# A change to a kernel

A Trainium2 kernel in raw Bass. Each change is traced through the code before it is run; then its result is given, and at the end why.

## The inputs

From the reference program:

~~~python
kernel_name = 'mk_seq_preln_d1_jaxref_r4_6215c9'
~~~

The reference program's inputs, by name, type and shape:

~~~text
L0_attn_x: float32 [8, 1024, 256]
L0_attn_in_proj_w: float32 [1024, 256]
L0_attn_conv_w: float32 [512, 512, 4]
L0_attn_conv_b: float32 [512]
L0_attn_dt_w: float32 [512, 512]
L0_attn_dt_b: float32 [512]
L0_attn_A_log: float32 [512, 16]
L0_attn_D: float32 [512]
L0_attn_B_w: float32 [16, 512]
L0_attn_C_w: float32 [16, 512]
L0_attn_out_w: float32 [256, 512]
L0_ffn_gate_w: float32 [8, 256]
L0_ffn_w_gate: float32 [8, 256, 352]
L0_ffn_w_up: float32 [8, 256, 352]
L0_ffn_w_down: float32 [8, 352, 256]
L0_ffn_sw_gate: float32 [256, 352]
L0_ffn_sw_up: float32 [256, 352]
L0_ffn_sw_down: float32 [352, 256]
L0_ffn_shared_gate_w: float32 [1, 256]
~~~

## The kernel

This version passes the check below. Parts that the changes do not touch are left out, as marked.

~~~python
from contextlib import ExitStack
import concourse.bass as bass
from concourse import mybir
F32 = mybir.dt.float32
F32R = mybir.dt.float32r
I32 = mybir.dt.int32
U32 = mybir.dt.uint32
ALU = mybir.AluOpType
ACT = mybir.ActivationFunctionType
AX = mybir.AxisListType
BATCH, SEQ, DM = 8, 1024, 256
DI, NS, TAPS = 512, 16, 4
EXPERTS, HID = 8, 352
TOK = BATCH * SEQ
P = 128
TC = 256
CHUNKS = TOK // TC
PER_SEQ = SEQ // TC
NT = TC // P
KM = DM // P
KD = DI // P
# ... lines 22 to 26 left out
TILE = TC
# ... lines 28 to 31 left out
HALO = TAPS - 1
NEAR = 4
PIECES = NS // NEAR
THRING = 2 * HB
VRING = 8
RING = 4
# ... lines 38 to 40 left out
BY_POOL = [0, 2, 4, 6, 8, 10, 12]
# ... lines 42 to 44 left out
CLIP_EXP = 0.006737946999085467
EVACS, PROJ_USES, POST_USES = 4, 8, 6
HEAD = 1
class Chunk:
    def __init__(self, quad, pos):
        self.quad, self.pos = quad, pos
        self.par = pos % 2
        self.pair = quad * 2 + pos // 2
        self.index = quad * 4 + pos
    def plus(self, n):
        k = self.pos + n
        return Chunk(self.quad + k // 4, k % 4)
    def fixed(self):
        return isinstance(self.index, int)
def wait(eng, sem, value):
    if not isinstance(value, int) or value > 0:
        eng.wait_ge(sem, value)
# ... lines 62 to 64 left out
def pool_products(n):
    return sum(1 for m in BY_POOL if m < n)
# ... lines 67 to 70 left out
def build(nc, x, wx, wconv, wz, wdt, wbc, wout, conv_b, dt_b, d_skip, a_log, wgate, wgu, wd, out):
# ... lines 72 to 74 left out
    b_scratch = nc.dram_tensor("b_scratch", [2, 2 * NS, TC], F32, kind="Internal").ap()
    ctx = ExitStack()
    with ctx:
        def sb(name, shape, dt=F32):
            return ctx.enter_context(nc.sbuf_tensor(name, shape, dt))
        def sem(name):
            return ctx.enter_context(nc.semaphore(name))
        w_gu = sb("w_gu", [P, KM, 2 * HID])
        w_dn = sb("w_dn", [P, HB, DM])
        w_conv = [sb(f"w_conv{i}", [P, TAPS, KM, DI], F32R) for i in range(2)]
        w_z = [sb(f"w_z{i}", [P, KM, DI], F32R) for i in range(2)]
        w_dt = sb("w_dt", [P, KD, DI])
        w_bc = sb("w_bc", [P, KD, 2 * NS])
        w_out = sb("w_out", [P, KD, DM])
        w_rt = sb("w_rt", [P, KM, FFNS])
        ident = sb("ident", [P, P])
        diag_d = sb("diag_d", [P, KD, P])
        vec = sb("vec", [P, 3, KD])
# ... lines 93 to 98 stand in the diff
        ones = sb("ones", [P, P])
        zeros = sb("zeros", [P, NT, ROW])
        step_i = sb("step_i", [P, TILES], I32)
        step_f = sb("step_f", [P, TILES])
        eps_col = sb("eps_col", [P, 1])
        neg_half = sb("neg_half", [P, NT])
        iota_i = sb("iota_i", [P, EXPERTS], I32)
        half_b = sb("half_b", [P, KD])
        two_col = sb("two_col", [P, 1])
        chunk_col = sb("chunk_col", [P, 1])
        minus_one = sb("minus_one", [P, NT])
# ... lines 110 to 117 left out
        p_shift = sb("p_shift", [P, NT])
        xnT = [sb(f"xnT{i}", [P, KM, HALO + TC], F32R) for i in range(2)]
        uT = [sb(f"uT{i}", [P, KD, TC]) for i in range(2)]
        b_row = sb("b_row", [2 * NS, TC])
        dtu = sb("dtu", [P, KD, TC])
        zs = [sb(f"zs{i}", [P, NT, DI]) for i in range(2)]
        y_tok = sb("y_tok", [P, NT, DI])
        b_all = [sb(f"b_all{i}", [P, NEAR, TC]) for i in range(2)]
        c_all = [sb(f"c_all{i}", [P, NEAR, TC]) for i in range(PIECES)]
        room = sb("room", [P, VRING + RING + 2, KD, TC])
        v = [room[:, i, :, :] for i in range(VRING)]
# ... lines 129 to 134 stand in the diff
        o_mv = sb("o_mv", [P, NT, 2])
        o_var = sb("o_var", [P, NT])
        o_rstd = sb("o_rstd", [P, NT])
        o_shift = sb("o_shift", [P, NT])
        xn2 = [sb(f"xn2_{i}", [P, NT, ROW]) for i in range(2)]
        xn2T = sb("xn2T", [P, KM, TC])
        lg = sb("lg", [P, NT, FFNS])
        top = sb("top", [P, NT, 8])
        top_i = sb("top_i", [P, NT, 8], U32)
        r_exp = sb("r_exp", [P, 2, NT])
# ... lines 145 to 163 left out
        assert max(2 * sum(k * n for _, k, n in parts), KD * (TAPS * DI + DM) + KM * DI) <= (VRING + RING + 2) * KD * TC
        late = room[:, :, :, :].rearrange("p r b t -> p (r b t)")
# ... lines 166 to 176 left out
        raw_z = late[:, KD * (TAPS * DI + DM):KD * (TAPS * DI + DM) + KM * DI].rearrange("p (k i) -> p k i", k=KM)
        raw_conv = late[:, 0:KD * TAPS * DI].rearrange("p (m t j) -> p m t j", m=KD, t=TAPS)
        raw_x = late[:, KD * TAPS * DI:KD * (TAPS * DI + DM)].rearrange("p (m i) -> p m i", m=KD)
        ids = [sb(f"ids{i}", [P, NT], U32) for i in range(4)]
        wts = [sb(f"wts{i}", [P, NT]) for i in range(4)]
        hid = sb("hid", [P, THRING, TC])
# ... lines 183 to 193 left out
        tap_loaded = [sem(f"tap_loaded{t}") for t in range(TAPS)]
# ... lines 195 to 198 left out
        comp_mm = sem("comp_mm")
        comp_done = sem("comp_done")
        low_done = sem("low_done")
# ... lines 202 to 205 left out
        c_loaded = [sem(f"c_loaded{i}") for i in range(PIECES)]
        pool_product = sem("pool_product")
        dve_product = sem("dve_product")
        dve_kept = sem("dve_kept")
# ... lines 210 to 216 left out
        evac = sem("evac")
        b_ready = sem("b_ready")
        zt_ready = sem("zt_ready")
        zs_done = sem("zs_done")
        sig_ready = sem("sig_ready")
        dt_ready = sem("dt_ready")
        dtu_ready = sem("dtu_ready")
        da_ready = sem("da_ready")
        v_mul = sem("v_mul")
        v_ready = sem("v_ready")
# ... lines 227 to 232 stand in the diff
        o_free = sem("o_free")
        post_step = sem("post_step")
        o_var_ready = sem("o_var_ready")
        o_rstd_ready = sem("o_rstd_ready")
        xn2_ready = sem("xn2_ready")
        top_ready = sem("top_ready")
        hot_ready = sem("hot_ready")
        dest_f_ready = sem("dest_f_ready")
        lg_done = sem("lg_done")
        r_den_ready = sem("r_den_ready")
# ... lines 243 to 267 left out
        sp_settled = sem("sp_settled")
        RSTD_STEPS = 4
        NORM_STEPS = NT + NT - 1
        POST_STEPS = 1 + NT + (NT - 1) + (NT - 1) + NT + 2
        EARLY_LOADS, SMALL_LOADS = 7, 4
        def v_slot(n, h):
            return v_bank[(2 * n + h) % V_BANKS]
        def halves(c, n):
            return (c.index * NS + n) * 2
        def products(c, n):
            return c.index * len(BY_POOL) + pool_products(n), (c.index * dve_products(NS) + dve_products(n)) * 2
# ... lines 279 to 284 stand in the diff
                return c, (k - V_BANKS) // 2, (k - V_BANKS) % 2
            last = [m for m in range(2 * NS) if m % V_BANKS == k][-1]
            return c.plus(-1), last // 2, last % 2
        def hid_slot(c, u):
            return (u + c.par * UNITS) % THRING
        def run(body):
            body.start()
            c0 = Chunk(0, 0)
            body(c0, None, c0.plus(1), c0.plus(2))
            for n in range(1, 4):
                c = c0.plus(n)
                body(c, c.plus(-1), c.plus(1), c.plus(2))
            with body.eng.Fori(1, CHUNKS // 4 - 1) as i:
                for n in range(4):
                    c = Chunk(i, n)
                    body(c, c.plus(-1), c.plus(1), c.plus(2))
            for n in range(CHUNKS - 4, CHUNKS + 1):
                c = c0.plus(n)
                body(c if n < CHUNKS else None, c.plus(-1), c.plus(1) if n + 1 < CHUNKS else None,
                     c.plus(2) if n + 2 < CHUNKS else None)
            body.before_tiles()
            for pos in range(4):
                body.tile(Chunk(0, pos), False)
            with body.eng.Fori(1, TILES // 4 - 1) as i:
                for pos in range(4):
                    body.tile(Chunk(i, pos), False)
            for pos in range(4):
                body.tile(Chunk(TILES // 4 - 1, pos), pos == 3)
        def counted(t):
            return Chunk(t.quad + CHUNKS // 4, t.pos)
        def late_of(post):
            return None if not post or (post.fixed() and post.index == 0) else post.plus(-1)
        LAST = Chunk(0, 0).plus(CHUNKS - 1)
# ... lines 318 to 322 left out
        def _(sp):
            def sp_wait(sem_, value):
                wait(sp, sem_, value)
                sp.sem_inc(sp_settled, 1)
            def load_x(c):
                sp_wait(pr_ready, c.plus(-2).index * PROJ_USES + 1)
# ... lines 329 to 332 left out
            def write_b(c):
                sp_wait(b_ready, c.index + 1)
                sp_wait(b_loaded[0], c.plus(-1).index * 32)
                sp_wait(b_loaded[1], c.plus(-1).index * 32)
                for p in range(PIECES):
                    sp_wait(c_loaded[p], c.plus(-1).index * 16)
                sp.dma_start(b_scratch[c.par, :, :], b_row[:, :]).then_inc(b_written, 16)
            def load_b(c, p):
                sp_wait(b_written, c.index * 16 + 16)
                sp_wait(v_mul, c.index * NS + NEAR * (p - 1))
                src = b_scratch[c.par, NEAR * p:NEAR * (p + 1), :].rearrange("n t -> (n t)") \
# ... lines 344 to 346 left out
            def load_c(c, p):
                sp_wait(b_written, c.index * 16 + 16)
                by_pool, by_dve = products(c.plus(-1), NEAR * (p + 1))
                if BY_POOL:
                    sp_wait(pool_product, by_pool)
                sp_wait(dve_product, by_dve)
                src = b_scratch[c.par, NS + NEAR * p:NS + NEAR * (p + 1), :].rearrange("n t -> (n t)") \
# ... lines 354 to 358 left out
            class Body(Phases):
                eng = sp
                def start(self):
# ... lines 362 to 364 left out
                    for t in range(TAPS):
# ... lines 366 to 383 left out
                    for p in range(PIECES - 1):
                        load_c(Chunk(0, 0), p)
                def __call__(self, scan, post, proj, norm):
                    if norm:
                        load_x(norm)
                    if scan:
                        load_c(scan, PIECES - 1)
                        load_b(scan, 2)
                        load_b(scan, 3)
                    if late_of(post):
                        store(late_of(post))
                    if scan:
                        load_res(scan)
                    if proj:
                        write_b(proj)
                        load_b(proj, 0)
                        load_b(proj, 1)
                        for p in range(PIECES - 1):
                            load_c(proj, p)
# ... lines 403 to 417 left out
                def tile(self, t, last):
# ... lines 419 to 422 left out
                    if not last:
                        self.load_tokens(t.plus(1))
# ... lines 425 to 433 left out
        def _(pe):
# ... lines 435 to 439 left out
            def proj_norm(c):
                pe.wait_ge(xn_ready, c.index * NT + NT)
                wait(pe, zs_done, c.index * NT - 1)
                transposes(pr_bank[0], [x_in[c.par][:, k, b * P:(b + 1) * P] for b in range(KM) for k in range(NT)]) \
                    .then_inc(pr_ready, 1)
            def proj_conv(c, half, j):
                pe.wait_ge(evac, c.index * EVACS + 1)
                wait(pe, zs_done, c.index * NT)
                if half == 0 and j == 0:
                    wait(pe, h_ready, units_out(c.plus(-3), 1))
                if half == 1 and j == 0:
                    wait(pe, mix_done, c.index - 2 + HEAD)
                col = (2 * half + j) * P
                for x_part, w_part in PASSES:
                    if x_part:
                        pe.wait_ge(xn_low, c.index + 1)
                    for n, (t, b) in enumerate((t, b) for t in range(TAPS) for b in range(KM)):
                        last = mm(pr_bank[1 - half][:, j * TC:(j + 1) * TC], w_conv[w_part][:, t, b, col:col + P],
                                  xnT[x_part][:, b, t:t + TC], start=(n == 0 and (x_part, w_part) == PASSES[0]),
                                  stop=(n == TAPS * KM - 1 and (x_part, w_part) == PASSES[-1]))
                if j == 1:
                    last.then_inc(pr_ready, 1)
            def proj_dt(c, half):
                pe.wait_ge(evac, c.index * EVACS + 3 + half)
                for j in range(2):
                    col = (2 * half + j) * P
                    for b in range(KD):
                        last = mm(pr_bank[half][:, j * TC:(j + 1) * TC], w_dt[:, b, col:col + P],
                                  uT[c.par][:, b, :], start=(b == 0), stop=(b == KD - 1))
                last.then_inc(pr_ready, 1)
            def proj_bc(c):
                pe.wait_ge(evac, c.index * EVACS + 3)
                for b in range(KD):
                    last = mm(pr_bank[1][0:2 * NS, 0:TC], w_bc[:, b, :], uT[c.par][:, b, :], start=(b == 0),
                              stop=(b == KD - 1))
                last.then_inc(pr_ready, 1)
            def proj_z(c, k):
                pe.wait_ge(dt_ready, c.index * NT + k + 1)
                if c.fixed() and c.index == 0:
                    pe.wait_ge(comp_done, TAPS * KM + 1)
                    pe.wait_ge(low_done, TAPS * KM + 1)
# ... lines 481 to 484 left out
            def skip(c):
                wait(pe, y_ready, c.index * NT)
                for k in range(NT):
                    for b in range(KD):
                        mm(tr_bank[k][:, b * P:(b + 1) * P], uT[c.par][:, b, k * P:(k + 1) * P], diag_d[:, b, :],
                           start=(b == 0), stop=False, skip_group_check=True)
            def state_transpose(c, n):
                by_pool, by_dve = products(c, n + 1)
                if n in BY_POOL:
                    pe.wait_ge(pool_product, by_pool)
                else:
                    pe.wait_ge(dve_product, by_dve)
                for k in range(NT):
                    for b in range(KD):
                        last = mm(tr_bank[k][:, b * P:(b + 1) * P], v[n % VRING][:, b, k * P:(k + 1) * P], ident[:, :],
                                  is_transpose=True, start=False, stop=(n == NS - 1), skip_group_check=True)
                last.then_inc(tr_ready, 1)
            def post_y(c, h):
                pe.wait_ge(y_ready, c.index * NT + NT)
                wait(pe, o_free, c.index * POST_USES + h + HEAD)
                if h == 0:
                    pe.wait_ge(h_ready, units_out(c.plus(-1), 2))
                transposes(o_bank, [y_tok[:, k, b * P:(b + 1) * P]
                                    for b in (2 * h, 2 * h + 1) for k in range(NT)]).then_inc(o_ready, 1)
            def post_out(c):
                pe.wait_ge(o_free, c.index * POST_USES + 2 + HEAD)
                for k in range(NT):
                    for b in range(KD):
                        last = mm(o_bank[:, k * DM:(k + 1) * DM], yT[:, b, k * P:(k + 1) * P], w_out[:, b, :],
                                  start=(b == 0), stop=(b == KD - 1))
# ... lines 515 to 539 left out
            def gate_up(c, u, w, xT, tiled):
# ... lines 541 to 550 left out
                for g in range(2):
                    col = g * HID + u * P
                    for b in range(KM):
                        last = mm(bank[0:rows, g * TC:(g + 1) * TC], w[:, b, col:col + rows], xT[:, b, :],
# ... lines 555 to 587 left out
            class Body(Phases):
                eng = pe
                def start(self):
                    pe.sem_inc(dn_ready, 1 + HEAD)
                    pe.wait_ge(x_part_loaded, 16)
                    for t in range(TAPS):
                        pe.wait_ge(tap_loaded[t], 16)
                        for b in range(KM):
                            n = t * KM + b
                            if n == TAPS * KM - 1:
                                pe.wait_ge(pool_const, 11)
                                pe.wait_ge(comp_done, 2 + 1)
                                pe.wait_ge(low_done, 2 + 1)
                                proj_norm(Chunk(0, 0))
                            for m in range(KD):
                                last = mm(banks[n][:, :], raw_x[:, m, b * P:(b + 1) * P],
                                          raw_conv[:, m, t, :], start=(m == 0), stop=(m == KD - 1))
                            last.then_inc(comp_mm, 1)
                    pe.wait_ge(comp_done, TAPS * KM)
                    pe.wait_ge(low_done, TAPS * KM)
                    pe.wait_ge(dve_const, 1)
                    pe.wait_ge(w_early, 16 * EARLY_LOADS)
                    for slot in range(NS):
                        project(Chunk(0, 0), slot)
                    proj_norm(Chunk(0, 1))
                def __call__(self, scan, post, proj, norm):
                    for slot in range(NS):
                        if slot == 0 and post:
                            state_transpose(post, NS - 2)
                            state_transpose(post, NS - 1)
# ... lines 618 to 621 left out
                        if slot == 2 and scan:
                            skip(scan)
                        if slot > 0 and slot % 2 == 0 and scan:
                            state_transpose(scan, slot - 2)
                            state_transpose(scan, slot - 1)
# ... lines 627 to 634 left out
                        if proj:
                            project(proj, slot)
# ... lines 637 to 644 left out
                def tile(self, t, last):
# ... lines 646 to 649 left out
                    if not last:
                        tile_transpose(t.plus(1))
                    gate_up(c, 1, t_gu[t.par], xtT[t.par], True)
                    if not (t.fixed() and t.index == 0):
                        self.tile_down(t.plus(-1))
                    gate_up(c, 2, t_gu[t.par], xtT[t.par], True)
                    if last:
                        self.tile_down(t)
                def tile_down(self, t):
                    pe.wait_ge(dn_loaded[t.par], t.pair * 16 + 16)
                    down(counted(t), t_dn[t.par], True)
            run(Body())
        @block.scalar
        def _(act):
            af = nc.scalar.activation
            def decays(c, n):
                if n == 0:
# ... lines 667 to 676 stand in the diff
                elif not (c.fixed() and c.index == 0 and c_ is not c):
                    if c_.pos != 3:
                        act.wait_ge(dve_kept, kept(c_, n_)[1] + h_ + 1)
                    else:
# ... lines 681 to 686 stand in the diff
            def normed(dst, src, scale, shift, ready):
                for k in range(NT):
                    af(dst[:, k, 0:DM], src[:, k, :], ACT.Identity, scale=scale[:, k:k + 1],
                       bias=shift[:, k:k + 1]).then_inc(ready, 1)
            def norm_apply(c):
                act.wait_ge(p_rstd_ready, (c.index + 1) * RSTD_STEPS)
                normed(x_in[c.par], x_in[c.par], p_rstd, p_shift, xn_ready)
            def take_normed(c):
                act.wait_ge(pr_ready, c.index * PROJ_USES + 1)
                wait(act, xn_low, c.index)
                for part in xnT:
                    tail = part[:, :, TC:TC + HALO] if c.pos else halo_zero[:, :, :]
                    af(part[:, :, 0:HALO], tail, ACT.Copy).then_inc(halo_done, 1)
                act.wait_ge(halo_done, c.index * 2 + 2)
                af(xnT[0][:, :, HALO:HALO + TC], pr_bank[0][:, :].rearrange("p (b t) -> p b t", b=KM), ACT.Copy) \
                    .then_inc(evac, 1)
            def project(c, slot):
                done = c.index * PROJ_USES
                if slot in (2, 5):
                    h = slot // 3
                    act.wait_ge(pr_ready, done + 2 + h)
                    for j in range(2):
                        b = 2 * h + j
                        last = af(uT[c.par][:, b, :], pr_bank[1 - h][:, j * TC:(j + 1) * TC], ACT.Identity,
                                  bias=vec[:, 0, b:b + 1])
                    last.then_inc(evac, 1)
                if slot in (7, 8):
                    h = slot - 7
                    act.wait_ge(pr_ready, done + 5 + h)
                    for j in range(2):
                        b = 2 * h + j
                        block_ = pr_bank[h][:, j * TC:(j + 1) * TC]
                        last = af(block_, block_, ACT.Tanh, scale=0.5, bias=half_b[:, b:b + 1])
                    last.then_inc(sig_ready, 1)
                if slot == 6:
                    act.wait_ge(pr_ready, done + 4)
                    wait(act, b_written, c.index * 16)
                    af(b_row[:, :], pr_bank[1][0:2 * NS, 0:TC], ACT.Copy).then_inc(evac, 1)
                    act.wait_ge(evac, (c.index + 1) * EVACS)
                    act.sem_inc(b_ready, 1)
                if slot in (10, 11):
                    k = slot - 10
                    act.wait_ge(pr_ready, done + 7 + k)
                    wait(act, y_ready, c.index * NT - NT)
                    af(zs[c.par][:, k, :], pr_bank[k][:, :], ACT.Tanh, scale=0.5).then_inc(zt_ready, 1)
            def finish(c, slot):
                if slot in (1, 2):
                    h = slot - 1
                    act.wait_ge(o_ready, c.index * POST_USES + h + 1)
                    af(yT[:, 2 * h:2 * h + 2, :], o_bank[:, :].rearrange("p (b t) -> p b t", b=2), ACT.Copy) \
# ... lines 737 to 741 left out
                if slot == 7:
                    act.wait_ge(o_ready, c.index * POST_USES + 4)
                    af(xn2T[:, :, :], o_bank[:, :].rearrange("p (b t) -> p b t", b=KM), ACT.Copy).then_inc(o_free, 1)
                if slot == 10:
                    act.wait_ge(top_ready, c.index + 1)
                    wait(act, second_done, c.index)
                    for k in range(NT):
                        af(r_exp[:, 0, k:k + 1], top[:, k, 0:1], ACT.Exp, scale=-1.0, bias=top[:, k, 1:2])
                    af(r_exp[:, 1, :], lg[:, :, EXPERTS], ACT.Exp, scale=-1.0).then_inc(r_exp_ready, 1)
                    act.wait_ge(r_exp_ready, c.index + 1)
                    af(r_den[:, :, :], r_exp[:, :, :], ACT.Identity, scale=2.0, bias=two_col[:, 0:1]) \
                        .then_inc(r_den_ready, 1)
                if slot == 11:
                    wait(act, token_done, c.index)
                    af(xn2[c.par][:, :, ID_COL].bitcast(U32), token_f[:, :], ACT.Copy).then_inc(id_ready, 1)
                    act.wait_ge(id_ready, c.index + 1)
                    af(token_f[:, :], token_f[:, :], ACT.Identity, bias=chunk_col[:, 0:1]).then_inc(token_done, 1)
                if slot == 12:
                    act.wait_ge(dest_f_ready, c.index + 1)
                    af(dest[c.par][:, :], dest_f[:, :], ACT.Copy).then_inc(dest_ready, 1)
            def gate(c, u, tiled):
# ... lines 763 to 766 left out
                af(hid[0:rows, hid_slot(c, u), :], bank[0:rows, 0:TC], ACT.Tanh, scale=0.5).then_inc(th_ready, 1)
            class Body(Phases):
                eng = act
                def start(self):
                    act.wait_ge(w_small, 16 * SMALL_LOADS)
                    af(a_exp[:, :, :], a_raw[:, :, :], ACT.Exp).then_inc(a_exp_done, 1)
                    for n in range(TAPS * KM):
                        if n == TAPS:
                            norm_apply(Chunk(0, 0))
                        if n < TAPS * KM - 1:
                            act.wait_ge(comp_mm, n + 1)
                        if n == TAPS * KM - 1:
                            act.wait_ge(pool_const, 11)
                            take_normed(Chunk(0, 0))
                            act.wait_ge(comp_mm, n + 1)
                        af(w_conv[0][:, n // KM, n % KM, :], banks[n][:, :], ACT.Copy).then_inc(comp_done, 1)
                    act.wait_ge(w_early, 16 * EARLY_LOADS)
                    af(w_z[0][:, :, :], raw_z, ACT.Copy).then_inc(comp_done, 1)
                    act.wait_ge(dve_const, 3)
                    norm_apply(Chunk(0, 1))
                    for slot in range(NS):
# ... lines 788 to 796 left out
                def __call__(self, scan, post, proj, norm):
                    def ahead(n):
                        return (None, 0) if not scan else (scan, n) if n < NS else (proj, n - NS)
                    for slot in range(NS):
                        c, n = ahead(slot + DECAY_LEAD)
                        if c:
                            decays(c, n)
                        c, n = ahead(slot + 1)
                        if c:
                            add_eps(c, n, 1)
                        if post:
                            finish(post, slot)
                        if proj:
# ... lines 810 to 815 stand in the diff
                        if norm and slot == 14:
                            take_normed(norm)
                        if scan and slot in BY_POOL and scan.pos != 3:
                            keep_last(scan, slot)
                        c, n = ahead(slot + 2)
                        if c:
                            add_eps(c, n, 0)
                def before_tiles(self):
                    self.turned(Chunk(0, 0))
                def turned(self, t):
                    act.wait_ge(o_ready, CHUNKS * POST_USES + t.index + 1)
                    af(xtT[t.par], o_bank[:, :].rearrange("p (b t) -> p b t", b=KM), ACT.Copy).then_inc(o_free, 1)
                def tile(self, t, last):
                    c = counted(t)
                    gate(c, 0, True)
                    if not last:
                        self.turned(t.plus(1))
                    gate(c, 1, True)
                    if not (t.fixed() and t.index == 0):
                        self.tile_out(t.plus(-1))
# ... lines 836 to 838 left out
                def tile_out(self, t):
# ... lines 840 to 843 left out
                    for k in range(NT):
                        last = af(yt[t.par][:, k, :], dn_bank(True)[:, k * DM:(k + 1) * DM], ACT.Copy,
                                  scale=wts[t.pos][:, k:k + 1])
# ... lines 847 to 851 left out
        def _(pool):
            def dt_times_u(c):
# ... lines 854 to 856 left out
                pool.wait_ge(dt_ready, c.index * 2 + 2)
                wait(pool, v_mul, c.index * NS)
                nc.gpsimd.tensor_tensor(out=dtu[:, :, :], in0=dt[c.par][:, :, :], in1=uT[c.par][:, :, :],
                                        op=ALU.mult).then_inc(dtu_ready, 1)
                pool.wait_ge(dtu_ready, c.index + 1)
            def c_times_state(c, n):
                pool.wait_ge(half_ready, halves(c, n + 1))
                if c.pos != 3:
                    pool.wait_ge(carry_done, kept(c, n + 1)[0])
                pool.wait_ge(c_loaded[n // NEAR], c.index * 16 + 16)
                row = c_all[n // NEAR][:, n % NEAR:n % NEAR + 1, :].to_broadcast([P, KD, TC])
                s = v[n % VRING][:, :, :]
                nc.gpsimd.tensor_tensor(out=s, in0=s, in1=row, op=ALU.mult).then_inc(pool_product, 1)
            def b_times_dtu(c, n):
                piece = n // NEAR
                if n == 0:
                    dt_times_u(c)
                if n % NEAR == 0:
                    pool.wait_ge(b_loaded[piece % 2], (c.index * 2 + piece // 2 + 1) * 16)
                wait(pool, tr_ready, c.index * NS + n - VRING + 1)
                row = b_all[piece % 2][:, n % NEAR:n % NEAR + 1, :].to_broadcast([P, KD, TC])
                nc.gpsimd.tensor_tensor(out=v[n % VRING][:, :, :], in0=dtu[:, :, :], in1=row, op=ALU.mult) \
                    .then_inc(v_mul, 1)
            def rstd(out, var, mv, shift, ready, done, c):
                pool.wait_ge(ready, c.index + 1)
                nc.gpsimd.tensor_tensor(out=var[:, :], in0=mv[:, :, 1], in1=ln_eps[:, :], op=ALU.add) \
# ... lines 883 to 887 left out
                nc.gpsimd.tensor_tensor(out=shift[:, :], in0=mv[:, :, 0], in1=out[:, :], op=ALU.mult) \
                    .then_inc(done, 1)
                pool.wait_ge(done, c.index * RSTD_STEPS + 3)
                nc.gpsimd.tensor_tensor(out=shift[:, :], in0=shift[:, :], in1=minus_one[:, :], op=ALU.mult) \
                    .then_inc(done, 1)
            def second_weight(c):
                pool.wait_ge(scat_done[c.par], c.pair * PICKS * NT * 16 + 16 + NT * 16)
                w = xn2[c.par][:, :, W_COL]
                nc.gpsimd.tensor_tensor(out=w, in0=w, in1=r_exp[:, 0, :], op=ALU.mult).then_inc(second_done, 1)
# ... lines 897 to 908 left out
            class Body(Phases):
                eng = pool
                def start(self):
# ... lines 912 to 932 left out
                    nc.gpsimd.memset(two_col[:, :], 2.0)
                    nc.gpsimd.memset(chunk_col[:, :], float(TC))
                    nc.gpsimd.memset(minus_one[:, :], -1.0)
                    nc.gpsimd.memset(ln_eps[:, :], LN_EPS)
                    nc.gpsimd.memset(neg_half[:, :], -0.5).then_inc(pool_const, 1)
                    pool.wait_ge(pool_const, 11)
                    for i in range(2):
                        pool.dma_start(xg[EXPERTS * CAP + i * P:EXPERTS * CAP + (i + 1) * P, :], zeros[:, i, :]) \
                            .then_inc(scat_done[i], 16)
                        pool.dma_start(out[TOK + i * P:TOK + (i + 1) * P, :], zeros[:, 0, 0:DM]) \
# ... lines 943 to 948 stand in the diff
                    for n in range(MUL_LEAD):
                        b_times_dtu(Chunk(0, 0), n)
                def __call__(self, scan, post, proj, norm):
                    for slot in range(NS):
                        if scan and slot - 1 in BY_POOL:
                            c_times_state(scan, slot - 1)
                        if post and slot == 5:
                            rstd(o_rstd, o_var, o_mv, o_shift, o_var_ready, o_rstd_ready, post)
                        if norm and slot == 3:
                            rstd(p_rstd, p_var, p_mv, p_shift, p_var_ready, p_rstd_ready, norm)
# ... lines 959 to 964 left out
                        if scan and n < NS:
                            b_times_dtu(scan, n)
                        if scan and proj and n >= NS:
                            b_times_dtu(proj, n - NS)
# ... lines 969 to 972 left out
                def tile(self, t, last):
                    if not (t.fixed() and t.index == 0):
                        self.send(t.plus(-1))
                    if last:
                        self.send(t)
                def send(self, t):
                    pool.wait_ge(yt_ready, t.index + 1)
                    pool.wait_ge(ids_ready, t.index + 1)
                    if not (t.fixed() and t.index == 0):
                        last = t.plus(-1)
                        pool.wait_ge(sent[last.par], (last.pair + 1) * NT * 16)
                    pool.sem_inc(pool_settled, 1)
                    for k in range(NT):
                        nc.gpsimd.indirect_dma_start(
                            out=out[:, :], out_offset=bass.IndirectOffsetOnAxis(
                                ap=ids[t.pos][:, k:k + 1], axis=0),
                            in_=yt[t.par][:, k, :], in_offset=None, compute_op=ALU.add).then_inc(sent[t.par], 16)
            run(Body())
        @block.vector
        def _(dve):
# ... lines 993 to 1003 left out
            def stats(c, src, st, mv, step, ready, done):
                wait(dve, done, c.index * RSTD_STEPS)
# ... lines 1006 to 1012 left out
            def norm_stats(c):
                dve.wait_ge(x_loaded[c.par], c.pair * 16 + 16)
                wait(dve, xn_ready, c.index * NT)
                stats(c, x_in[c.par], p_st, p_mv, Steps(norm_step, NORM_STEPS, c), p_var_ready, p_rstd_ready)
            def low_normed(c):
                dve.wait_ge(evac, c.index * EVACS + 1)
                vec_e.tensor_tensor(out=xnT[1][:, :, HALO:HALO + TC],
                                    in0=pr_bank[0][:, :].rearrange("p (b t) -> p b t", b=KM),
                                    in1=xnT[0][:, :, HALO:HALO + TC], op=ALU.subtract).then_inc(xn_low, 1)
            def proj_dt(c, h):
                dve.wait_ge(sig_ready, c.index * 2 + h + 1)
                vec_e.tensor_scalar(out=dt[c.par][:, 2 * h:2 * h + 2, :],
                                    in0=pr_bank[h][:, :].rearrange("p (j t) -> p j t", j=2),
                                    scalar1=1.0, scalar2=2.0 * DT_MIN, op0=ALU.add, op1=ALU.max) \
                    .then_inc(dt_ready, 1)
            def proj_gate(c, k):
                dve.wait_ge(zt_ready, c.index * NT + k + 1)
                g = zs[c.par][:, k, :]
                vec_e.scalar_tensor_tensor(out=g, in0=g, scalar=1.0, in1=pr_bank[k][:, :], op0=ALU.add,
                                           op1=ALU.mult).then_inc(zs_done, 1)
# ... lines 1033 to 1056 stand in the diff
                for h in range(2):
                    dve.wait_ge(half_ready, halves(c, n) + h + 1)
                    vec_e.tensor_tensor(out=v[n % VRING][:, 2 * h:2 * h + 2, :],
                                        in0=v_slot(n, h)[:, :].rearrange("p (j t) -> p j t", j=2), in1=row,
# ... lines 1061 to 1066 stand in the diff
                dve.wait_ge(zs_done, (c.index + 1) * NT)
                for k in range(NT):
                    vec_e.scalar_tensor_tensor(out=y_tok[:, k, :], in0=tr_bank[k][:, :], scalar=0.5,
                                               in1=zs[c.par][:, k, :], op0=ALU.mult, op1=ALU.mult) \
                        .then_inc(y_ready, 1)
            def finish(c, slot, step):
                if slot == 0:
                    post_gate(c)
                if slot == 4:
                    dve.wait_ge(o_ready, c.index * POST_USES + 3)
                    dve.wait_ge(res_loaded, c.index * 16 + 16)
                    r = x1[c.par][:, :, :].rearrange("p k d -> p (k d)")
                    step.did(vec_e.tensor_tensor(out=r, in0=o_bank[:, :], in1=r, op=ALU.add))
# ... lines 1080 to 1082 left out
                if slot == 9:
# ... lines 1084 to 1097 left out
                    vec_e.tensor_tensor(
                        out=hot[:, :, :, :],
                        in0=o_bank[:, NT * FFNS:NT * FFNS + EXPERTS].unsqueeze(1).unsqueeze(1).to_broadcast(full),
                        in1=top_i[:, :, 0:PICKS].rearrange("p k n -> p n k").unsqueeze(3).to_broadcast(full),
# ... lines 1102 to 1104 left out
                if slot == 11:
# ... lines 1106 to 1109 left out
                    for n in range(PICKS):
                        last = vec_e.tensor_tensor(
                            out=picked[:, n, :, :],
                            in0=o_bank[:, 0:NT * EXPERTS].rearrange("p (k e) -> p k e", k=NT), in1=hot[:, n, :, :],
                            op=ALU.mult)
# ... lines 1115 to 1117 left out
                    vec_e.tensor_reduce(dest_f[:, :], picked[:, :, :, :].rearrange("p n k e -> p (n k) e"), AX.X,
                                        ALU.add).then_inc(dest_f_ready, 1)
                    assert step.k == POST_STEPS, step.k
            def gated(c, u, tiled):
# ... lines 1122 to 1124 left out
                vec_e.scalar_tensor_tensor(out=h, in0=h, scalar=1.0, in1=gu_bank(c, u, tiled)[0:rows, 0:TC],
                                           op0=ALU.add, op1=ALU.mult).then_inc(hg_ready, 1)
                dve.wait_ge(hg_ready, c.index * UNITS + u + 1)
                vec_e.tensor_tensor(out=h, in0=h, in1=gu_bank(c, u, tiled)[0:rows, TC:2 * TC], op=ALU.mult) \
                    .then_inc(h_ready, 1)
            def mix(c):
                dve.wait_ge(dn_ready, c.index + 2 + HEAD)
                for k in range(NT):
                    r = x1[c.par][:, k, :]
                    last = vec_e.scalar_tensor_tensor(out=r, in0=dn_bank(False)[:, k * DM:(k + 1) * DM],
                                                      scalar=w_sh[c.par][:, k:k + 1], in1=r, op0=ALU.mult,
                                                      op1=ALU.add)
                last.then_inc(mix_done, 1)
            def tile_table():
# ... lines 1139 to 1147 left out
                did(vec_e.tensor_tensor(
                    out=n_gt[:, :, :], in0=n_tok[:, :].unsqueeze(2).to_broadcast([P, EXPERTS, TOK // TILE]),
                    in1=t_row[:, 0:TOK // TILE].unsqueeze(1).to_broadcast([P, EXPERTS, TOK // TILE]), op=ALU.is_gt))
                did(vec_e.tensor_reduce(n_tiles[:, :], n_gt[:, :, :], AX.X, ALU.add))
                did(vec_e.tensor_tensor_scan(n_incl[:, :], ones[:, 0:EXPERTS], n_tiles[:, :], 0.0, ALU.mult, ALU.add))
                did(vec_e.tensor_tensor(out=past[:, :, :], in0=n_incl[:, :].unsqueeze(1).to_broadcast(full),
                                        in1=step_f[:, :].unsqueeze(2).to_broadcast(full), op=ALU.is_le))
                did(vec_e.tensor_reduce(t_exp[:, :], past[:, :, :], AX.X, ALU.add))
                did(vec_e.tensor_tensor(out=past_t[:, :, :], in0=past[:, :, :],
                                        in1=n_tiles[:, :].unsqueeze(1).to_broadcast(full), op=ALU.mult))
                did(vec_e.tensor_reduce(t_used[:, :], past_t[:, :, :], AX.X, ALU.add))
# ... lines 1159 to 1161 left out
                did(vec_e.tensor_tensor(out=t_row[:, :], in0=t_row[:, :], in1=t_used[:, :], op=ALU.add))
# ... lines 1163 to 1165 left out
            class Body(Phases):
                eng = dve
                def start(self):
# ... lines 1169 to 1171 left out
                    dve.wait_ge(w_small, 16 * SMALL_LOADS)
                    dve.wait_ge(pool_const, 11)
                    for b in range(KD):
                        last = vec_e.tensor_scalar(out=diag_d[:, b, :], in0=ident[:, :], scalar1=vec[:, 2, b:b + 1],
                                                   scalar2=None, op0=ALU.mult)
                    last.then_inc(dve_const, 1)
                    vec_e.tensor_copy(step_f[:, :], step_i[:, :])
                    vec_e.tensor_copy(token_f[:, :], token_i[:, :])
                    vec_e.tensor_copy(iota_f[:, :], iota_i[:, :]).then_inc(dve_const, 1)
                    dve.wait_ge(dve_const, 2)
                    vec_e.tensor_scalar_mul(first_row[:, :], iota_f[:, :], float(CAP))
# ... lines 1183 to 1188 stand in the diff
                    norm_stats(Chunk(0, 0))
                    for n in range(TAPS * KM):
                        if n == TAPS * KM - 1:
                            low_normed(Chunk(0, 0))
                            dve.wait_ge(w_early, 16 * EARLY_LOADS)
                            vec_e.tensor_scalar_mul(w_bc[:, :, 0:NS], w_bc[:, :, 0:NS], 0.5)
                        dve.wait_ge(comp_done, n + 1)
                        vec_e.tensor_tensor(out=w_conv[1][:, n // KM, n % KM, :], in0=banks[n][:, :],
                                            in1=w_conv[0][:, n // KM, n % KM, :], op=ALU.subtract) \
                            .then_inc(low_done, 1)
                    dve.wait_ge(comp_done, TAPS * KM + 1)
                    vec_e.tensor_tensor(out=w_z[1][:, :, :], in0=raw_z, in1=w_z[0][:, :, :], op=ALU.subtract) \
                        .then_inc(low_done, 1)
                    norm_stats(Chunk(0, 1))
                    dve.wait_ge(a_max_done, 1)
                    vec_e.tensor_scalar(out=a_flag[:, :], in0=a_max[:, 1:2], scalar1=CLIP, scalar2=None,
                                        op0=ALU.is_gt).then_inc(dve_const, 1)
                    dve.wait_ge(dve_const, 5)
                    self.flag = dve.value_load(a_flag[0:1, 0:1], min_val=0, max_val=1)
                    dve.wait_ge(evac, 3)
                    for h in range(2):
                        proj_dt(Chunk(0, 0), h)
                        dve.wait_ge(dt_ready, h + 1)
                        last = vec_e.tensor_tensor(out=dtu[:, 2 * h:2 * h + 2, :], in0=dt[0][:, 2 * h:2 * h + 2, :],
                                                   in1=uT[0][:, 2 * h:2 * h + 2, :], op=ALU.mult)
# ... lines 1214 to 1219 stand in the diff
                    for slot in range(NS):
                        if scan:
                            scans(scan, slot, self.flag)
                        if scan and slot not in BY_POOL:
                            c_times_state(scan, slot)
                        if post:
# ... lines 1226 to 1231 stand in the diff
                        if norm and slot == 15:
                            low_normed(norm)
                        if norm and slot == 2:
                            norm_stats(norm)
                        if post:
                            for u in units_of(slot, GATE_SLOT):
                                gated(post, u, False)
                            if slot == MIX_SLOT and late_of(post):
                                mix(late_of(post))
                def before_tiles(self):
                    mix(LAST)
                    tile_table()
                def tile(self, t, last):
# ... lines 1245 to 1247 left out
                    if not (t.fixed() and t.quad == 0):
                        dve.wait_ge(sent[t.par], (t.pair - 1) * NT * 16)
                    vec_e.tensor_copy(ids[t.pos][:, :], xt[t.par][:, :, ID_COL].bitcast(U32))
                    vec_e.tensor_copy(wts[t.pos][:, :], xt[t.par][:, :, W_COL]).then_inc(ids_ready, 1)
# ... lines 1252 to 1254 left out
def kernel(**inputs):
# ... lines 1256 to 1270 left out
    arrays = {
        "x": cont(g["L0_attn_x"].reshape(TOK, DM)),
        "wx": rows(in_w[0:DI]),
        "wconv": cont(g["L0_attn_conv_w"].transpose(1, 2, 0).reshape(KD, P, TAPS, DI).transpose(1, 0, 2, 3)),
# ... lines 1275 to 1293 left out
~~~

## The check

Each version is built for the chip and then run in the instruction-level simulator with its race detector on. The run must end, and the outputs must be finite and agree with the reference within bounds. A version can fail by a data race, a semaphore race, a deadlock, NaN or inf, wrong values, a read of memory that it has not written, or a refusal by the build. The simulator fills memory that was never written with NaN and refuses most reads of bytes that still belong to an earlier tile. The race detector takes semaphore waits and drains, with what follows from them, as order. Queue order serves between TensorE's matmuls and transposes, except in the row-tile case below; on another engine it does not order a compute instruction's write after an earlier compute instruction's read, whatever the distance. It also counts as data races, when nothing orders them, two engines on one PSUM bank and 32-partition quadrant, reads included; two matmuls from different row tiles of one tiling mode into one bank and quadrant; and two Pool instructions in which different Q7 cores both read or both write the same 16 partitions, the cores being counted from each operand's start partition. A wait on an engine's compute instruction covers its earlier compute instructions. Most reads of SBUF or PSUM bytes last written under another tensor's name are refused, padding included.

## Change 1, to the kernel above

~~~diff
--- before.py
+++ after.py
@@ -93,6 +93,7 @@
         a_raw = sb("a_raw", [P, KD, NS])
         a_exp = sb("a_exp", [P, KD, NS])
         neg_a = sb("neg_a", [P, KD, NS])
+        neg_a_by_state = sb("neg_a_by_state", [P, NS, KD])
         a_max = sb("a_max", [P, 2])
         a_flag = sb("a_flag", [P, 1], I32)
         upper = sb("upper", [P, P])
@@ -129,6 +130,8 @@
         da = [room[:, VRING + i, :, :] for i in range(RING)]
         dt = [room[:, VRING + RING + i, :, :] for i in range(2)]
         carry = sb("carry", [P, NS, KD])
+        first_da = sb("first_da", [P, NS, KD])
+        lead_in = sb("lead_in", [P, NS, KD])
         yT = sb("yT", [P, KD, TC])
         x1 = [sb(f"x1_{i}", [P, NT, DM]) for i in range(2)]
         o_st = sb("o_st", [P, NT, 6])
@@ -227,6 +230,11 @@
         clip_done = sem("clip_done")
         half_ready = sem("half_ready")
         carry_done = sem("carry_done")
+        da_zeroed = sem("da_zeroed")
+        first_arg = sem("first_arg")
+        first_da_ready = sem("first_da_ready")
+        lead_ready = sem("lead_ready")
+        lead_added = sem("lead_added")
         tr_ready = sem("tr_ready")
         y_ready = sem("y_ready")
         o_ready = sem("o_ready")
@@ -279,6 +287,8 @@
         def kept(c, n):
             before_c = c.quad * 3 + min(c.pos, 3)
             return before_c * len(BY_POOL) + pool_products(n), (before_c * dve_products(NS) + dve_products(n)) * 2
+        def carried(c):
+            return c.quad * 3 + c.pos - 1
         def before(c, n, h):
             k = 2 * n + h
             if k >= V_BANKS:
@@ -667,10 +677,12 @@
                     act.wait_ge(dt_ready, c.index * NT + NT)
                 wait(act, half_ready, halves(c, n - RING + 1))
                 for b in range(KD):
-                    last = af(da[n % RING][:, b, :], dt[c.par][:, b, :], ACT.Exp, scale=neg_a[:, b, n:n + 1])
+                    last = af(da[n % RING][:, b, 1:TC], dt[c.par][:, b, 1:TC], ACT.Exp, scale=neg_a[:, b, n:n + 1])
                 last.then_inc(da_ready, 1)
             def add_eps(c, n, h):
                 act.wait_ge(v_mul, c.index * NS + n + 1)
+                if c.pos:
+                    act.wait_ge(lead_added, carried(c) * (NS // 2) + n // 2 + 1)
                 c_, n_, h_ = before(c, n, h)
                 if n_ in BY_POOL:
                     wait(act, half_ready, halves(c_, n_) + h_ + 1)
@@ -681,6 +693,9 @@
                         act.wait_ge(dve_product, products(c_, n_)[1] + h_ + 1)
                 af(v_slot(n, h)[:, :], v[n % VRING][:, 2 * h:2 * h + 2, :].rearrange("p b t -> p (b t)"), ACT.Identity,
                    bias=eps_col[:, 0:1]).then_inc(v_ready, 1)
+            def first_decays(c):
+                act.wait_ge(first_arg, carried(c) + 1)
+                af(first_da[:, :, :], first_da[:, :, :], ACT.Exp).then_inc(first_da_ready, 1)
             def keep_last(c, n):
                 act.wait_ge(half_ready, halves(c, n + 1))
                 af(carry[:, n, :], v[n % VRING][:, :, TC - 1], ACT.Copy).then_inc(carry_done, 1)
@@ -810,6 +825,8 @@
                             project(proj, slot)
                         if norm and slot == 4:
                             norm_apply(norm)
+                        if proj and proj.pos and slot == 10:
+                            first_decays(proj)
                         if post:
                             for u in units_of(slot, GATE_SLOT):
                                 gate(post, u, False)
@@ -943,6 +960,10 @@
                             .then_inc(dump_zero, 16)
                     for n in range(2):
                         rstd(p_rstd, p_var, p_mv, p_shift, p_var_ready, p_rstd_ready, Chunk(0, n))
+                    pool.wait_ge(comp_done, TAPS * KM + 1)
+                    pool.wait_ge(low_done, TAPS * KM + 1)
+                    pool.wait_ge(comp_mm, TAPS * KM)
+                    nc.gpsimd.memset(room[:, VRING:VRING + RING, :, 0:1], 0.0).then_inc(da_zeroed, 1)
                     pool.wait_ge(dve_const, 4)
                     nc.gpsimd.partition_all_reduce(a_max[:, 1:2], a_max[:, 0:1], P, bass.bass_isa.ReduceOp.max) \
                         .then_inc(a_max_done, 1)
@@ -1033,24 +1054,37 @@
             def scans(c, n, flag):
                 with dve.If(flag > 0):
                     dve.wait_ge(da_ready, c.index * NS + n + 1)
-                    vec_e.tensor_scalar_max(da[n % RING][:, :, :], da[n % RING][:, :, :], CLIP_EXP).then_inc(clip_done, 1)
+                    vec_e.tensor_scalar_max(da[n % RING][:, :, 1:TC], da[n % RING][:, :, 1:TC], CLIP_EXP).then_inc(clip_done, 1)
                     dve.wait_ge(clip_done, c.index * NS + n + 1)
                     settle()
                 dve.wait_ge(da_ready, c.index * NS + n + 1)
-                by_pool, by_dve = kept(c.plus(-1), n + 1)
-                if c.pos and n in BY_POOL:
-                    dve.wait_ge(carry_done, by_pool)
-                if c.pos and n not in BY_POOL:
-                    dve.wait_ge(dve_kept, by_dve)
                 for h in range(2):
                     dve.wait_ge(v_ready, halves(c, n) + h + 1)
-                    for j in range(2):
-                        b = 2 * h + j
-                        init = carry[:, n, b:b + 1] if c.pos else 0.0
-                        p = v_slot(n, h)[:, j * TC:(j + 1) * TC]
-                        s = v[n % VRING][:, b, :] if n in BY_POOL else p
-                        last = vec_e.tensor_tensor_scan(s, da[n % RING][:, b, :], p, init, ALU.mult, ALU.add)
-                    last.then_inc(half_ready, 1)
+                    decay = da[n % RING][:, 2 * h:2 * h + 2, :].rearrange("p b t -> p (b t)")
+                    p = v_slot(n, h)[:, :]
+                    s = v[n % VRING][:, 2 * h:2 * h + 2, :].rearrange("p b t -> p (b t)") if n in BY_POOL else p
+                    vec_e.tensor_tensor_scan(s, decay, p, 0.0, ALU.mult, ALU.add).then_inc(half_ready, 1)
+            def first_args(c):
+                dve.wait_ge(dt_ready, c.index * NT + NT)
+                wait(dve, lead_ready, carried(c) * PIECES)
+                vec_e.tensor_tensor(out=first_da[:, :, :], in0=neg_a_by_state[:, :, :],
+                                    in1=dt[c.par][:, :, 0].unsqueeze(1).to_broadcast([P, NS, KD]), op=ALU.mult) \
+                    .then_inc(first_arg, 1)
+            def add_lead(c, n):
+                if n % NEAR == 0:
+                    by_pool, by_dve = kept(c.plus(-1), n + NEAR)
+                    dve.wait_ge(carry_done, by_pool)
+                    dve.wait_ge(dve_kept, by_dve)
+                    dve.wait_ge(first_da_ready, carried(c) + 1)
+                    wait(dve, lead_added, carried(c) * (NS // 2))
+                    vec_e.scalar_tensor_tensor(out=lead_in[:, n:n + NEAR, :], in0=first_da[:, n:n + NEAR, :],
+                                               scalar=CLIP_EXP, in1=carry[:, n:n + NEAR, :], op0=ALU.max,
+                                               op1=ALU.mult).then_inc(lead_ready, 1)
+                    dve.wait_ge(lead_ready, carried(c) * PIECES + n // NEAR + 1)
+                dve.wait_ge(v_mul, c.index * NS + n + 2)
+                firsts = room[:, n % VRING:n % VRING + 2, :, 0]
+                vec_e.tensor_tensor(out=firsts, in0=firsts, in1=lead_in[:, n:n + 2, :], op=ALU.add) \
+                    .then_inc(lead_added, 1)
             def c_times_state(c, n):
                 dve.wait_ge(c_loaded[n // NEAR], c.index * 16 + 16)
                 row = c_all[n // NEAR][:, n % NEAR:n % NEAR + 1, :].to_broadcast([P, 2, TC])
@@ -1061,6 +1095,8 @@
                                         op=ALU.mult).then_inc(dve_product, 1)
                     last = v_slot(n, h)[:, :].rearrange("p (j t) -> p j t", j=2)[:, :, TC - 1]
                     if c.pos != 3:
+                        if c.pos:
+                            dve.wait_ge(lead_ready, carried(c) * PIECES + n // NEAR + 1)
                         vec_e.tensor_copy(carry[:, n, 2 * h:2 * h + 2], last).then_inc(dve_kept, 1)
             def post_gate(c):
                 dve.wait_ge(tr_ready, (c.index + 1) * NS)
@@ -1183,6 +1219,7 @@
                     vec_e.tensor_scalar_mul(base[:, :], iota_f[:, :], float(CAP))
                     dve.wait_ge(a_exp_done, 1)
                     vec_e.tensor_scalar_mul(half_b[:, :], vec[:, 1, :], 0.5)
+                    vec_e.tensor_scalar_mul(neg_a_by_state[:, :, :], a_exp[:, :, :].rearrange("p b n -> p n b"), -0.5)
                     vec_e.tensor_scalar_mul(neg_a[:, :, :], a_exp[:, :, :], -0.5).then_inc(dve_const, 1)
                     vec_e.reduce_max(a_max[:, 0:1], a_exp[:, :, :].rearrange("p b n -> p (b n)"), AX.X) \
                         .then_inc(dve_const, 1)
@@ -1214,6 +1251,7 @@
                     last.then_inc(dtu_ready, 1)
                     proj_gate(Chunk(0, 0), 0)
                     proj_gate(Chunk(0, 0), 1)
+                    dve.wait_ge(da_zeroed, 1)
                     low_normed(Chunk(0, 1))
                 def __call__(self, scan, post, proj, norm):
                     step = Steps(post_step, POST_STEPS, post) if post else None
@@ -1226,6 +1264,12 @@
                             finish(post, slot, step)
                         if proj and slot in (8, 9):
                             proj_dt(proj, slot - 8)
+                        if proj and proj.pos and slot == 9:
+                            first_args(proj)
+                        if scan and slot % 2:
+                            c, n = (scan, slot + 3) if slot + 3 < NS else (proj, slot + 3 - NS)
+                            if c and c.pos:
+                                add_lead(c, n)
                         if proj and slot == 11:
                             proj_gate(proj, 0)
                             proj_gate(proj, 1)
~~~

### Trace

1. Hunks in order.
 - New SBUF tensor `neg_a_by_state` [P,16,4].
 - New `first_da` and `lead_in`, [P,16,4] each.
 - Semaphores `da_zeroed`, `first_arg`, `first_da_ready`, `lead_ready`, `lead_added`.
 - `carried(c)` = quad*3 + pos - 1.
 - `decays` writes columns 1..255 of `da` only.
 - `add_eps` waits on `lead_added`. `first_decays` does an Exp in place on `first_da`.
 - ScalarE calls `first_decays(proj)` at slot 10.
 - Pool memsets column 0 of the four `da` planes of `room`.
 - `scans` clips columns 1..255 and runs one 512-element scan per half with initial 0.0; the `carry_done` and `dve_kept` waits leave it. `first_args` and `add_lead` are new.
 - `c_times_state` waits on `lead_ready` before its carry copy.
 - VectorE start fills `neg_a_by_state` and waits on `da_zeroed`.
 - The VectorE body calls `first_args` at slot 9 and `add_lead` at odd slots.

2. Arithmetic of the merged scan. Does the second block inherit state from the first? Decay column 0 of each block is 0, so at element 256 the state becomes 0*s + p. For pos > 0, p holds v + lead + eps with lead = max(first_da, CLIP_EXP)*carry, which is the old first step. For pos 0 the old initial value was 0.0, and the new one is equal. The unconditional max matches the clip when the flag is set. With the flag off, CLIP itself is on a line left out, so that case is not settled here.

3. Who writes the zero column? `room[:, 8:12, :, 0:1]` is memset by Pool after `comp_mm` 8, `comp_done` 9 and `low_done` 9, so PE, ScalarE and VectorE have finished with `raw_x`, `raw_conv` and `raw_z` in the same tensor. VectorE waits `da_zeroed` 1 before the loop, hence before any scan. ScalarE writes only columns 1:TC, disjoint bytes. Closed by `dve.wait_ge(da_zeroed, 1)`.

4. Could the start section block? Pool's new waits need ScalarE's and VectorE's start copies. VectorE reaches `low_done` 9 before it waits for `a_max_done`, and Pool's second `rstd` needs `norm_stats(Chunk(0, 1))`, issued after `low_done` 9 and before the `a_max_done` wait. No cycle appears there.

5. Operands. The scan reads `da` in SBUF and `p`, described by `v_slot`, with the output at `p` or in `v`; each half is contiguous, 2*256 = 512 elements. `first_da`, `carry` and `lead_in` are SBUF tensors starting at partition 0. `room[:, k:k+2, :, 0]` with k = n % 8 in {0,2,4,6} stays within planes 0..7 and steps only along the free dimension, as the Trainium skill's SBUF page demands. Growth is 3*256 = 768 bytes per partition, and no total can be formed.

6. Carry ordering. Can chunk c overwrite `carry` before the lead for c has read it? `keep_last(c, n)` needs `half_ready` of c, the scan needs `v_ready`, and `add_eps` needs `lead_added`, which VectorE issues after `dve.wait_ge(lead_ready, ...)`. The VectorE copy has its own `lead_ready` wait. The reader takes `kept(c.plus(-1), n + NEAR)` on both counters. For n = 12 that is kept(.,16): 7 on the Pool side and 9*2 = 18 halves, matching the producers. Ordered.

7. ScalarE against `add_lead`. At ScalarE slot 2 the end issues `add_eps(c, 4, 0)`, which needs pair 2; VectorE adds n = 4 at slot 1. At slot 14 the end issues `add_eps(proj, 0, 0)`; VectorE adds proj n = 0 at slot 13. The counts `carried(c)*8 + n//2 + 1` agree with 8 additions per carried chunk. This wait is met on its own terms.

8. Reuse of `first_da`. `first_args(proj)` overwrites all 16 states. Are all readers of the previous contents ahead of it? The readers are the `add_lead` calls with n % 4 == 0:
 - slot 13 of the previous body: n = 0;
 - slot 1: n = 4;
 - slot 5: n = 8;
 - slot 9: slot + 3 = 12, so n = 12.
 The body order at slot 9 is `if proj and proj.pos and slot == 9: first_args(proj)`, and below it `if scan and slot % 2: ... add_lead(c, n)`. The reader with n = 12 is therefore issued after the overwrite.

9. Does the wait in `first_args` tolerate that order? It is `wait(dve, lead_ready, carried(c) * PIECES)` with PIECES = 16//4 = 4.
 - First body: scan chunk 0, proj chunk 1, carried = 0*3 + 1 - 1 = 0. The wait value is 0 and `wait` emits nothing. At slot 11 n = 14 belongs to scan with pos 0, so nothing runs. At slot 13 `add_lead(chunk 1, 0)` raises `lead_ready` to 1. At slot 15 n = 2 adds to the first columns without touching `lead_ready`.
 - Second body: scan chunk 1, post chunk 0, proj chunk 2. Slot 1 runs n = 4, so `lead_ready` is 2. Slot 3 runs n = 6, no change. Slot 5 runs n = 8, giving 3. Slot 7 runs n = 10, no change. Slot 9: `first_args(chunk 2)` has carried = 1 and waits for `lead_ready` >= 4.
 The value is 3. The only increment of `lead_ready` is in `add_lead`, on the same VectorE stream, and the fourth comes from n = 12, issued just below this wait. A semaphore wait holds the engine's in-order stream, so the fourth increment is never issued.

10. Could that wait be skipped or counted otherwise? `carried(c)` for chunk 2 is the integer 1, so `wait` takes the `wait_ge` branch. No other engine touches `lead_ready` in the printed code. ScalarE then stalls at slot 10, at the latest in `first_decays(chunk 2)` on `first_arg` 2, and the other engines run dry behind it. The same point recurs for proj pos 3 (carried 3q+2 against 4*(3q+2) - 1 increments), but chunk 2 meets it first.

11. Could an earlier race or bad value be met first? In the first body the new accesses are `first_args(chunk 1)`, the in-place Exp after `first_arg` 1, and the lead after `first_da_ready` 1. `first_da` has no earlier reader then. `neg_a_by_state` is written before the `neg_a` increment of `dve_const`, and VectorE later waits `dve_const` 5, so its write is complete. The added first columns wait for `v_mul`, and Pool reuses the planes only after `tr_ready`. No earlier failure shows.

12. Weighing: the merged scan, the zero column and the carry hand-over close. VectorE's wait for its own later `lead_ready` increment is certain on every schedule, in the second body at slot 9. The forecast is that the kernel hangs there.

Verdict before the run: it deadlocks (chance of passing: 3 in 100).

### Result

The version deadlocked.

~~~text
DeadlockException: Deadlock detected!
simulate(): machine quiescent with 46 timeline(s) still parked — deadlock:
  core 0 I-12249: parked on SemWait { wait: SyncWait { sync_type: semaphore, id: 145, ant_name: Some("half_ready"), wait_mode: sem_ge_imm, wait_value: Some(54), wait_reg: None }, receive_overhead_ns: 8 }
  core 0 I-14516: parked on SemWait { wait: SyncWait { sync_type: semaphore, id: 150, ant_name: Some("lead_ready"), wait_mode: sem_ge_imm, wait_value: Some(4), wait_reg: None }, receive_overhead_ns: 7 }
  core 0 I-232: parked on SemWait { wait: SyncWait { sync_type: semaphore, id: 124, ant_name: Some("pool_product"), wait_mode: sem_ge_imm, wait_value: Some(13), wait_reg: None }, receive_overhead_ns: 0 }
  core 0 I-2674: parked on SemWait { wait: SyncWait { sync_type: semaphore, id: 155, ant_name: Some("o_free"), wait_mode: sem_ge_imm, wait_value: Some(7), wait_reg: None }, receive_overhead_ns: 29 }
[cut]
~~~

## Trying a fix

Steps 8 and 9 found this: the message's `lead_ready` wait for 4 is `first_args` of chunk 2, above its own fourth increment. `half_ready` 54 and `pool_product` 13 await state 10, behind it; the list is cut. The repair must issue `add_lead` for n = 12 first.

~~~diff
--- before.py
+++ after.py
@@ -1265,10 +1265,10 @@
                         if proj and slot in (8, 9):
                             proj_dt(proj, slot - 8)
-                        if proj and proj.pos and slot == 9:
-                            first_args(proj)
                         if scan and slot % 2:
                             c, n = (scan, slot + 3) if slot + 3 < NS else (proj, slot + 3 - NS)
                             if c and c.pos:
                                 add_lead(c, n)
+                        if proj and proj.pos and slot == 9:
+                            first_args(proj)
                         if proj and slot == 11:
                             proj_gate(proj, 0)
~~~

At slot 9 the n = 12 call now raises `lead_ready` to 4 before `first_args(chunk 2)` waits for it; the same holds for every later position. `first_da` is overwritten only after its last reader. The new risk is that `first_arg` now follows the `v_mul` wait for states 12 and 13, which depends on the left-out `MUL_LEAD` but needs nothing from ScalarE's slot 10. No count or space changes. A race in later chunks, which the deadlock hid, remains possible. Chance of passing: 84 in 100.

The patched version passed the check.

The run confirms that the build, the values and the race detector accept the new order, but not that the other hunks are proven one by one; the patched version was not run on a chip. The patch cures the fault: the guard on `first_da` stays. It gives up only the earlier issue of `first_args` at slot 9, ahead of the n = 12 lead.

## Why change 1 failed

The rule is that a wait holds back later work of its engine. It comes from the Trainium skill: its PSUM page makes VectorE's queue strict FIFO, and its hang page lists unsatisfiable semaphore waits as a cause. Before the change neither `first_da` nor this wait existed, and `scans` waited on counts of the previous chunk. A chip would hang too (not run).

The trace in hindsight. Steps 8 and 9 decided it, and both hold. Step 10's ScalarE stall comes before `first_decays(chunk 2)`: `add_eps` runs earlier in slot 10 with its own `half_ready` wait, which needs state 10, and the printed part of the message shows no `first_arg` wait. Step 2 left the unclipped case open because `CLIP` is not printed; the patched version keeps that unconditional max, so its values are within the check's bounds for these inputs. The passing run also bears out the closures in steps 3 to 7 in the simulator.

To carry over. When a change refills a buffer in place behind a count of its own readers, list the slot at which the same engine issues each counted reader, and check that the last one precedes the wait, using the first chunk whose wait value is above zero.
